# Seven-product (Strassen–Winograd) first expert layer for the wide late slots, with its operand sums kept in spare buffers and its instructions pinned in program order

A Trainium2 kernel in Tile, reviewed for correctness before it was run.

## The reference

~~~python
import numpy as np
import jax
import jax.numpy as jnp
def _softmax(x, axis=-1):
    return jax.nn.softmax(x, axis=axis)
def _gelu(x):
    return jax.nn.gelu(x, approximate=True)
def _silu(x):
    return jax.nn.silu(x)
def _sigmoid(x):
    return jax.nn.sigmoid(x)
def _layernorm(x, axis=-1, eps=1e-05):
    m = jnp.mean(x, axis=axis, keepdims=True)
    v = jnp.var(x, axis=axis, keepdims=True)
    return (x - m) / jnp.sqrt(v + eps)
def _scatter_add(tgt, idx, src, axis=0):
    return tgt.at[idx].add(src)
def _segment_sum(src, seg, n):
    return jax.ops.segment_sum(src, seg, n)
kernel_name = 'mk_flamingo_gated_d1_seqx_r4_717db2'
def setup_inputs(seed: int=0):
    np.random.seed(seed)
    _w = jnp.asarray
    def _rec_inputs():
        import jax
        import jax.numpy as jnp
        _rk = jax.random.key(seed)
        x = -0.0002928 + 1 * jax.random.normal(jax.random.fold_in(_rk, 1), (4, 1024, 256), jnp.float32)
        _lenS = 1024 - jax.random.randint(jax.random.fold_in(_rk, 7), (4,), 0, max(1, 1024 // 4) + 1, jnp.int32)
        _lenS2 = 64 - jax.random.randint(jax.random.fold_in(_rk, 8), (4,), 0, max(1, 64 // 4) + 1, jnp.int32)
        _ctx_1024P = jax.random.normal(jax.random.fold_in(_rk, 11), (4, 16, 256), jnp.float32)
        _ctx_1024c = jax.random.dirichlet(jax.random.fold_in(_rk, 511), 0.3 * jnp.ones((16,), jnp.float32), (4, 64))
        _ctx_1024t = jnp.einsum('bsk,bkd->bsd', _ctx_1024c, _ctx_1024P)
        _ctx_1024t = _ctx_1024t * jax.lax.rsqrt(jnp.mean(jnp.square(_ctx_1024t)) + 1e-12) * 0.953939
        ctx_1024 = -1.39393e-06 + 0.999914 * (_ctx_1024t + 0.3 * jax.random.normal(jax.random.fold_in(_rk, 611), (4, 64, 256), jnp.float32))
        _g = jax.random.normal(jax.random.fold_in(_rk, 9001), (2, 1), jnp.float32)
        _g = jnp.sign(_g) * jnp.maximum(jnp.abs(_g), 1.0) + (_g == 0) * 1.0
        g_xattn = _g[0]
        g_ffn = _g[1]
        return (x, ctx_1024, g_xattn, g_ffn)
    x, ctx_1024, g_xattn, g_ffn = _rec_inputs()
    def _L0_xattn_setup():
        import jax, jax.numpy as jnp
        import numpy as np
        B, L, D_MODEL = (2, 512, 256)
        N_HEADS, D_K = (16, 64)
        key = jax.random.key(seed)
        ks = jax.random.split(key, 8)
        std = float(np.sqrt(2.0 / (D_MODEL + D_K)))
        std_p = float(np.sqrt(1.0 / (N_HEADS * D_K)))
        return {'q': jax.random.normal(ks[0], (B, L, D_MODEL), jnp.float32), 'k': jax.random.normal(ks[1], (B, L, D_MODEL), jnp.float32), 'v': jax.random.normal(ks[2], (B, L, D_MODEL), jnp.float32), 'w_qs': jax.random.normal(ks[3], (N_HEADS, D_MODEL, D_K), jnp.float32) * std, 'w_ks': jax.random.normal(ks[4], (N_HEADS, D_MODEL, D_K), jnp.float32) * std, 'w_vs': jax.random.normal(ks[5], (N_HEADS, D_MODEL, D_K), jnp.float32) * std, 'w_proj': jax.random.normal(ks[6], (D_MODEL, N_HEADS * D_K), jnp.float32) * std_p, 'b_proj': jnp.zeros((D_MODEL,), jnp.float32)}
    _L0_xattn_all = _L0_xattn_setup()
    _L0_xattn_in = {k: v for k, v in _L0_xattn_all.items() if k in ('w_qs', 'w_ks', 'w_vs', 'w_proj', 'b_proj')}
    del _L0_xattn_all
    def _L0_ffn_setup():
        import jax, jax.numpy as jnp
        import numpy as np
        K = 2
        key = jax.random.key(seed)
        k1, k2, k3, k4 = jax.random.split(key, 4)
        B, S, D, E, F = (2, 256, 256, 8, 1024)
        x = jax.random.normal(k1, (B, S, D), dtype=jnp.float32)
        gate_w = jax.random.normal(k2, (E, D), dtype=jnp.float32) * (1.0 / np.sqrt(D))
        w1 = jax.random.normal(k3, (E, D, F), dtype=jnp.float32) * (1.0 / np.sqrt(D))
        w2 = jax.random.normal(k4, (E, F, D), dtype=jnp.float32) * (1.0 / np.sqrt(F))
        return {'x': x, 'gate_w': gate_w, 'w1': w1, 'w2': w2}
    _L0_ffn_all = _L0_ffn_setup()
    _L0_ffn_in = {k: v for k, v in _L0_ffn_all.items() if k in ('gate_w', 'w1', 'w2')}
    del _L0_ffn_all
    return {'x': x, 'ctx_1024': ctx_1024, 'g_xattn': g_xattn, 'g_ffn': g_ffn, 'L0_xattn_w_qs': _L0_xattn_in['w_qs'], 'L0_xattn_w_ks': _L0_xattn_in['w_ks'], 'L0_xattn_w_vs': _L0_xattn_in['w_vs'], 'L0_xattn_w_proj': _L0_xattn_in['w_proj'], 'L0_xattn_b_proj': _L0_xattn_in['b_proj'], 'L0_ffn_gate_w': _L0_ffn_in['gate_w'], 'L0_ffn_w1': _L0_ffn_in['w1'], 'L0_ffn_w2': _L0_ffn_in['w2']}
def reference(x, ctx_1024, g_xattn, g_ffn, L0_xattn_w_qs, L0_xattn_w_ks, L0_xattn_w_vs, L0_xattn_w_proj, L0_xattn_b_proj, L0_ffn_gate_w, L0_ffn_w1, L0_ffn_w2):
    import jax
    import jax.numpy as jnp
    def _L0_xattn_ref(q, k, v, w_qs, w_ks, w_vs, w_proj, b_proj):
        import jax, jax.numpy as jnp
        import numpy as np
        B, L, D_MODEL = (2, 512, 256)
        N_HEADS, D_K = (16, 64)
        qh = jnp.einsum('bld,hdk->hblk', q, w_qs)
        kh = jnp.einsum('bld,hdk->hblk', k, w_ks)
        vh = jnp.einsum('bld,hdk->hblk', v, w_vs)
        attn = jax.nn.softmax(jnp.einsum('hblk,hbmk->hblm', qh, kh), axis=-1)
        out = jnp.einsum('hblm,hbmk->hblk', attn, vh) * qh
        out = out.transpose(1, 2, 0, 3).reshape(q.shape[0], q.shape[1], -1)
        return out @ w_proj.T + b_proj
    def _L0_ffn_ref(x, gate_w, w1, w2):
        import jax, jax.numpy as jnp
        import numpy as np
        K = 2
        D = x.shape[-1]
        xt = x.reshape(-1, D)
        T = xt.shape[0]
        E = gate_w.shape[0]
        logits = jnp.einsum('td,ed->te', xt, gate_w)
        w_topk, sel = jax.lax.top_k(logits, K)
        w_topk = jax.nn.softmax(w_topk.astype(jnp.float32), axis=-1).astype(x.dtype)
        combine = jnp.zeros((T, E), dtype=x.dtype)
        combine = combine.at[jnp.arange(T)[:, None], sel].add(w_topk)
        h = jax.nn.silu(jnp.einsum('td,edf->tef', xt, w1))
        y = jnp.einsum('tef,efd->ted', h, w2)
        out = jnp.einsum('ted,te->td', y, combine)
        return out.reshape(x.shape)
    x = x + jnp.tanh(g_xattn[0]) * _L0_xattn_ref(_layernorm(x, axis=-1), ctx_1024, ctx_1024, L0_xattn_w_qs, L0_xattn_w_ks, L0_xattn_w_vs, L0_xattn_w_proj, L0_xattn_b_proj)
    x = x + jnp.tanh(g_ffn[0]) * _L0_ffn_ref(_layernorm(x, axis=-1), L0_ffn_gate_w, L0_ffn_w1, L0_ffn_w2)
    return x
_drawn_inputs = setup_inputs
def setup_inputs(seed=0):
    import zlib
    import numpy as np
    out = dict(_drawn_inputs(seed))
    spreads = {'L0_xattn_b_proj': (0.0, 0.1)}
    factors = {}
    for name, (base, spread) in spreads.items():
        noise = np.random.default_rng([zlib.crc32(name.encode()), seed]).standard_normal(out[name].shape)
        drawn = base * np.exp(spread * noise) if base else spread * noise
        out[name] = jnp.asarray(drawn.astype(out[name].dtype))
    for name, factor in factors.items():
        out[name] = (out[name] * factor).astype(out[name].dtype)
    return out
~~~

## The kernel before

This version passed the check below.

Parts that the change does not touch are left out, as marked.

~~~python
from contextlib import ExitStack, nullcontext
import concourse.bass as bass
import concourse.tile as tile
from concourse import mybir
from concourse._compat import with_exitstack
from concourse.masks import make_identity
F32 = mybir.dt.float32
I32 = mybir.dt.int32
AF = mybir.ActivationFunctionType
ALU = mybir.AluOpType
AX = mybir.AxisListType
PSUM = bass.MemoryType.PSUM
P = 128
EPS = 1e-5
NOWHERE = 1 << 20
@with_exitstack
def kernel_body(
    ctx: ExitStack,
    tc: tile.TileContext,
    x: bass.AP,
    context: bass.AP,
    g_xattn: bass.AP,
# ... lines 23 to 32 left out
):
    nc = tc.nc
    B, L, D = x.shape
    M = context.shape[1]
    H, _, DK = w_qs.shape
    E, _, F = w1.shape
    assert (D, M, DK, H % 2, F % P) == (256, 64, 64, 0, 0)
    T = 4
    G = T * P
    NG = B * L // G
    GB = L // G
    NP = H // 2
    NC = D // P
    NF = F // P
    N = B * L
    S = 2 * P
    NS = (2 * N + E * (S - 1)) // S
    SPARE = NS - 2 * N // S
    HG = NG // 2
    NA = -(-(2 * HG * G - E * (S - 1)) // S)
    NB = NS - NA
    SIXES, FIVES = 6, 5
    NW = SIXES + FIVES
    OFTEN, RARELY = 20, 22
    HALF = P // 2
    SPAN = N + 6 * HALF
    BEHIND = 12 * S
    Q = 32
    RW = D + 8
    const = ctx.enter_context(tc.tile_pool(name="const", bufs=1))
    blocks = ctx.enter_context(tc.tile_pool(name="blocks", bufs=1))
    shares = {"group": 8, "weight": 7, "hidden": 2}
    soft = ctx.enter_context(tc.tile_pool(name="soft", bufs=2))
    npool = ctx.enter_context(tc.tile_pool(name="n", bufs=3))
    rows = ctx.enter_context(tc.tile_pool(name="rows", bufs=2))
    work = ctx.enter_context(tc.tile_pool(name="work", bufs=3))
    routed = ctx.enter_context(tc.tile_pool(name="routed", bufs=6))
    small = ctx.enter_context(tc.tile_pool(name="small", bufs=3))
    ps2 = ctx.enter_context(tc.tile_pool(name="ps2", bufs=2, space=PSUM))
    ps1 = ctx.enter_context(tc.tile_pool(name="ps1", bufs=4, space=PSUM))
    def block(shape, name, share):
        return blocks.tile(shape, F32, tag=share, bufs=shares[share], name=name)
    def bank(name, spare=False):
        if spare:
            return ps2.tile([P, 2, 512], F32, tag="ps2", name=name)[:, 0]
        return ps1.tile([P, 512], F32, tag="ps1", name=name)
    xf = x.rearrange("b l d -> (b l) d").rearrange("(g t p) d -> g p t d", p=P, t=T)
    of = out.rearrange("b l d -> (b l) d").rearrange("(g t p) d -> g p t d", p=P, t=T)
    ctx_sb = soft.tile([P, NC, D], F32, tag="pr", name="ctx_sb")
# ... lines 82 to 84 left out
    dram = ctx.enter_context(tc.tile_pool(name="dram", bufs=1, space=bass.MemoryType.DRAM))
    table_rows = E * SPAN + BEHIND
    table = dram.tile([table_rows, RW], F32, tag="table", name="table")
    outf = out.rearrange("b l d -> (b l) d")
    kept = [const.tile([P, T * RW], F32, tag=f"x{g}", name=f"x{g}") for g in range(NG)]
# ... lines 90 to 93 left out
    def later(load):
        for first in first_loads:
            tc.add_manual_dep(
# ... lines 97 to 101 left out
        return load
    def load_heads(w, name, queues, share, heads_of):
        t = block([P, NC, H, DK], name, share)
        def load(heads):
# ... lines 106 to 129 left out
    bias = const.tile([P, D], F32, tag="bias", name="bias")
    nc.sync.dma_start(bias, b_proj.partition_broadcast(P))
    tg = const.tile([P, 2], F32, tag="tg", name="tg")
    nc.sync.dma_start(tg[:, 0:1], g_xattn.partition_broadcast(P))
    nc.sync.dma_start(tg[:, 1:2], g_ffn.partition_broadcast(P))
    W = P // T
    gw = const.tile([P, NC, W], F32, tag="gw", name="gw")
# ... lines 137 to 145 left out
    ident = const.tile([P, P], F32, tag="ident", name="ident")
# ... lines 147 to 149 left out
    eps = const.tile([P, 1], F32, tag="eps", name="eps")
    nc.vector.memset(eps, EPS)
    power = const.tile([P, 1], F32, tag="power", name="power")
    nc.vector.memset(power, -0.5)
    before = const.tile([P, E, E], F32, tag="before", name="before")
# ... lines 155 to 157 left out
    earlier = const.tile([P, P], F32, tag="earlier", name="earlier")
# ... lines 159 to 162 left out
    ones = const.tile([P, P], F32, tag="ones", name="ones")
    nc.gpsimd.memset(ones, 1.0)
    start_row = const.tile([P, E], F32, tag="start_row", name="start_row")
    nc.gpsimd.iota(start_row, pattern=[[SPAN, E]], base=0, channel_multiplier=0, allow_small_or_imprecise_dtypes=True)
    token = const.tile([P, N // P], I32, tag="token", name="token")
    nc.gpsimd.iota(token, pattern=[[P, N // P]], base=0, channel_multiplier=1)
    edge = const.tile([1, N // HALF + 1], F32, tag="edge", name="edge")
    nc.gpsimd.iota(edge, pattern=[[HALF, N // HALF + 1]], base=0, channel_multiplier=0, allow_small_or_imprecise_dtypes=True)
    slot_no = const.tile([1, NB], F32, tag="slot_no", name="slot_no")
    nc.gpsimd.iota(slot_no, pattern=[[1, NB]], base=0, channel_multiplier=0, allow_small_or_imprecise_dtypes=True)
    next_expert = const.tile([1, 3 * E], F32, tag="next_expert", name="next_expert")
# ... lines 174 to 176 left out
    second_half = const.tile([P, 1], I32, tag="second_half", name="second_half")
    nc.gpsimd.memset(second_half, 0)
    nc.gpsimd.memset(second_half[HALF:], 1)
    taken = const.tile([P, E], F32, tag="taken", name="taken")
# ... lines 181 to 186 left out
    empty = const.tile([P, RW], F32, tag="empty", name="empty")
# ... lines 188 to 191 left out
    def apart(tensor, dma, part=None, behind=()):
# ... lines 193 to 195 left out
        for writer in writers:
            tc.add_manual_dep(
# ... lines 198 to 204 left out
    def clear(i, n):
# ... lines 206 to 213 left out
        )
    def pinned(instruction, pin=True):
        if pin:
            tc.keep_in_program_order(instruction)
    def ln_stats(groups, name):
        n = len(groups) * T
        mv = small.tile([P, n, 2], F32, tag="mv", name=f"mv_{name}")
        for i in range(n):
            st = small.tile([P, 6], F32, tag="st", name=f"st_{name}_{i}")
# ... lines 223 to 225 left out
        rstd = small.tile([P, n, 1], F32, tag="rstd", name=f"rstd_{name}")
# ... lines 227 to 233 left out
    def ln_norm(g, stats, name):
        mv, rstd = stats[g]
        nT[g] = npool.tile([P, NC, G], F32, tag="nT", name=f"nT_{name}_{g}")
# ... lines 237 to 240 left out
        elif first:
            keep = npool.tile([P, T, D], F32, tag="nT", name=f"keep_{name}_{g}")
        pt = [bank(f"pt_{name}_{g}_{c}", first) for c in range(NC)]
        for t in range(T):
            xn = keep[:, t, :] if keep is not None else work.tile([P, D], F32, tag="xn", name=f"xn_{name}_{g}_{t}")
# ... lines 246 to 262 left out
    def transposed_context():
# ... lines 264 to 272 left out
        ctxT = npool.tile([P, NC, B * M], F32, tag="nT", name="ctxT")
# ... lines 274 to 299 left out
    def values(ctxT):
        n = 512 // P
        for b0 in range(0, B, 2):
            for p0 in range(0, NP, n):
# ... lines 304 to 321 left out
                yield
    def halves(name, share="group"):
        return [block([P, NP // 2, G], f"{name}_{i}", share) for i in range(2)]
    def of_pair(t, p):
# ... lines 326 to 340 left out
    def probabilities(g, t, qT):
        sc = ps2.tile([P, NP // 2, 2, 2, M], F32, tag="ps2", name=f"sc_{g}_{t}")
# ... lines 343 to 351 left out
        mx = small.tile([P, H], F32, tag="mx", name=f"mx_{g}_{t}")
        nc.vector.tensor_reduce(mx, scv, AX.X, ALU.max)
        pr = soft.tile([P, H, M], F32, tag="pr", name=f"pr_{g}_{t}")
# ... lines 355 to 358 left out
        sm = small.tile([P, H], F32, tag="sm", name=f"sm_{g}_{t}")
# ... lines 360 to 365 left out
        return pr
    def transpose_probabilities(g, t, pr, aT):
        prv = pr.rearrange("p (i j) m -> p i (j m)", j=2)
        n = 512 // P
# ... lines 370 to 408 left out
    R = GB * T
    def scores_of(shape, name):
        return small.tile([P] + shape, F32, tag=name.split("_")[0], bufs=1, name=name)
    def logits(g, lg):
# ... lines 413 to 422 left out
        lT = work.tile([P, D], F32, tag="xn", name=f"lT_{g}")[:, :P]
# ... lines 424 to 430 left out
    def route(lg, name):
        cmp = soft.tile([P, 2, R, E, E], F32, tag="pr", name=f"cmp_{name}")
# ... lines 433 to 456 left out
        nc.vector.tensor_scalar(tot, tot, tg[:, 1:2], None, ALU.mult)
        weight = scores_of([R, E], f"weight_{name}")
        nc.vector.tensor_tensor(
            weight, lg, tot.unsqueeze(2).to_broadcast([P, R, E]), ALU.mult
        )
        return rank, weight, chosen, prior
    def place(groups, routing, name):
        rank, weight, chosen, prior = routing
        pr = bank(f"prow_{name}")[:, : R * E]
        nc.tensor.matmul(pr, earlier, chosen.rearrange("p t e -> p (t e)"), start=True, stop=False)
        nc.tensor.matmul(pr, ones, prior.rearrange("p t e -> p (t e)"), start=False, stop=True)
        row = scores_of([R, E], f"row_{name}")
        nc.vector.tensor_tensor(
            row,
            pr.rearrange("p (t e) -> p t e", e=E),
            start_row.unsqueeze(1).to_broadcast([P, R, E]),
            ALU.add,
        )
        of_choice = soft.tile([P, 2, 2, R, E], F32, tag="pr", name=f"of_choice_{name}")
        for k in range(2):
            nc.vector.scalar_tensor_tensor(of_choice[:, k, 0], rank, float(k), row, ALU.is_equal, ALU.mult)
            nc.vector.scalar_tensor_tensor(of_choice[:, k, 1], rank, float(k), weight, ALU.is_equal, ALU.mult)
        found = small.tile([P, 2, 2, R], F32, tag="found", bufs=1, name=f"found_{name}")
        nc.vector.tensor_reduce(found, of_choice, AX.X, ALU.add)
        to_row = routed.tile([P, 2, R], I32, tag="to_row", bufs=B, name=f"to_row_{name}")
# ... lines 482 to 509 left out
    def counts(name):
        pn = bank(f"pn_{name}")[:, :E]
        nc.tensor.matmul(pn, ones, taken, start=True, stop=True)
        count = const.tile([1, E], F32, tag=f"count_{name}", name=f"count_{name}")
        nc.vector.tensor_copy(count, pn[0:1, :])
        return count
    def edges_past(count, step, n, op, name, lowest=0):
        e = count.shape[1]
        full = soft.tile([1, e, n], F32, tag="pr", name=f"full_{name}")
        nc.vector.tensor_tensor(
# ... lines 520 to 524 left out
        past = const.tile([1, e], F32, tag=f"past_{name}", name=f"past_{name}")
        nc.vector.tensor_reduce(past, full, AX.X, ALU.add)
        return past
    def sum_before(slots, name):
        terms = soft.tile([1, E, E], F32, tag="pr", name=f"terms_{name}")
# ... lines 530 to 532 left out
        total = const.tile([1, E], F32, tag=f"total_{name}", name=f"total_{name}")
        nc.vector.tensor_reduce(total, terms, AX.X, ALU.add)
        return total
    def vector(shape, name):
        return const.tile([1] + shape, F32, tag=name, name=name)
    def units_past(of, end, name):
        n, e = of.shape[1], end.shape[1]
        past = soft.tile([1, n, e], F32, tag="pr", name=f"behind_{name}")
        nc.vector.tensor_tensor(
            past,
            of.unsqueeze(2).to_broadcast([1, n, e]),
            end.unsqueeze(1).to_broadcast([1, n, e]),
            ALU.is_ge,
        )
        return past
    def sum_of_past(past, steps, out, name):
        n, e = past.shape[1:]
        terms = soft.tile([1, n, e], F32, tag="pr", name=f"steps_{name}")
        nc.vector.tensor_tensor(terms, past, steps.unsqueeze(1).to_broadcast([1, n, e]), ALU.mult)
        nc.vector.tensor_reduce(out, terms, AX.X, ALU.add)
    def early_table():
        count = counts("a")
        nc.vector.tensor_scalar(count, count, -float(S), None, ALU.add)
        slots = edges_past(count, 4, N // S, ALU.is_ge, "a")
        left = sum_before(slots, "a")
        nc.vector.tensor_scalar(left, left, -1.0, float(NA), ALU.mult, ALU.add)
        nc.vector.tensor_scalar(left, left, 0.0, None, ALU.max)
        nc.vector.tensor_tensor(slots, slots, left, ALU.min)
        end = sum_before(slots, "end_a")
        nc.vector.tensor_tensor(end, end, slots, ALU.add)
        skip = vector([E], "skip_a")
        nc.vector.tensor_scalar(skip, slots, -float(S), float(SPAN), ALU.mult, ALU.add)
        past = units_past(slot_no[:, :NA], end, "a")
        where = vector([2, NA], "where_a")
        nc.vector.tensor_reduce(where[:, 0], past, AX.X, ALU.add)
        nc.vector.tensor_scalar(where[:, 0], where[:, 0], float(E - 1), None, ALU.min)
        sum_of_past(past, skip, where[:, 1], "skip_a")
        nc.vector.scalar_tensor_tensor(
            where[:, 1], slot_no[:, :NA], float(S), where[:, 1], ALU.mult, ALU.add
        )
        table = const.tile([1, 2, NA], I32, tag="table_a", name="table_a")
        nc.vector.tensor_copy(table, where)
        return table, slots
    def late_table(done):
        count = counts("b")
        v = nc.vector
        def total(of, name):
            out = vector([1], name)
            v.tensor_reduce(out, of, AX.X, ALU.add)
            return out
        def granted(wanted, limit, name):
# ... lines 584 to 587 left out
        extra = edges_past(count, 1, N // HALF, ALU.is_gt, "halves")
        scaled = vector([E], "scaled")
        v.tensor_scalar(scaled, extra, float(HALF), None, ALU.mult)
        fours = edges_past(scaled, 4, N // S, ALU.is_ge, "fours", 4)
        v.scalar_tensor_tensor(extra, fours, -4.0, extra, ALU.mult, ALU.add)
        v.tensor_tensor(fours, fours, done, ALU.subtract)
        wanted = vector([E], "wanted")
        v.scalar_tensor_tensor(wanted, fours, -2.0, extra, ALU.mult, ALU.add)
# ... lines 596 to 598 left out
        beyond = total(fours, "beyond")
        v.tensor_scalar(beyond, beyond, -float(OFTEN), None, ALU.add)
        spare = total(extra, "spare")
        room = vector([1], "room")
        v.tensor_scalar(room, spare, -float(HALF), float(HALF * (2 * SIXES + FIVES)), ALU.mult, ALU.add)
        room = edges_past(room, 4, E, ALU.is_ge, "room4", 4)
        v.tensor_tensor(room, room, beyond, ALU.min)
        v.scalar_tensor_tensor(wanted, fours, 2.0, extra, ALU.mult, ALU.subtract)
        v.tensor_scalar(wanted, wanted, 5.5, None, ALU.is_gt)
        fewer = granted(wanted, room, "fewer")
        v.tensor_scalar(spare, spare, -float(2 * SIXES + FIVES), None, ALU.add)
        v.scalar_tensor_tensor(spare, beyond, -1.0, spare, ALU.mult, ALU.min)
        v.tensor_tensor(fours, fours, fewer, ALU.subtract)
        v.scalar_tensor_tensor(extra, fewer, 4.0, extra, ALU.mult, ALU.add)
        v.tensor_scalar(wanted, extra, 3.0, None, ALU.is_equal)
        more = granted(wanted, spare, "more")
        v.tensor_tensor(fours, fours, more, ALU.add)
        v.scalar_tensor_tensor(extra, more, -3.0, extra, ALU.mult, ALU.add)
        v.tensor_scalar(scaled, extra, float(HALF), None, ALU.mult)
        sixes = edges_past(scaled, 2, 4, ALU.is_ge, "sixes", 2)
        fives = vector([E], "fives")
        v.scalar_tensor_tensor(fives, sixes, -2.0, extra, ALU.mult, ALU.add)
        over = total(sixes, "over")
        v.tensor_scalar(over, over, -float(SIXES), None, ALU.add)
        left = total(fives, "left")
        v.tensor_scalar(left, left, -float(FIVES), None, ALU.add)
        v.scalar_tensor_tensor(left, over, -1.0, left, ALU.mult, ALU.min)
        raised = granted(fives, left, "raised")
        v.tensor_tensor(wanted, fours, sixes, ALU.subtract)
        v.tensor_tensor(wanted, wanted, fives, ALU.subtract)
        v.tensor_tensor(wanted, wanted, sixes, ALU.min)
        split = granted(wanted, over, "split")
        v.tensor_tensor(raised, raised, split, ALU.subtract)
        v.tensor_tensor(sixes, sixes, raised, ALU.add)
        v.tensor_tensor(fives, fives, raised, ALU.subtract)
        v.tensor_tensor(fives, fives, split, ALU.add)
        units = vector([3, E], "units")
# ... lines 636 to 638 left out
        v.scalar_tensor_tensor(wanted, units[:, 0], 2.0, units[:, 1], ALU.mult, ALU.add)
        v.tensor_tensor(extra, extra, wanted, ALU.subtract)
        v.scalar_tensor_tensor(fours, extra, 0.0, fours, ALU.is_gt, ALU.add)
        v.scalar_tensor_tensor(fours, extra, 4.0, fours, ALU.is_gt, ALU.add)
        v.tensor_tensor(fours, fours, units[:, 0], ALU.subtract)
        v.tensor_tensor(units[:, 2], fours, units[:, 1], ALU.subtract)
        sizes = (S + 2 * HALF, S + HALF, S)
        start = vector([3 * E + 1], "start")
# ... lines 647 to 653 left out
        skip = vector([3 * E], "skip")
        v.tensor_tensor(skip, start[:, 1:], start[:, : 3 * E], ALU.subtract)
        for k in range(3):
            of = skip[:, k * E : (k + 1) * E]
            v.scalar_tensor_tensor(of, units[:, k], -float(sizes[k]), of, ALU.mult, ALU.add)
        end = vector([3, E], "end")
        for k in range(3):
# ... lines 661 to 664 left out
        in_use = const.tile([1, 1], I32, tag="in_use", name="in_use")
        v.tensor_copy(in_use, end[:, 2, E - 1 :])
        gap = vector([3], "gap")
        v.tensor_tensor(gap[:, 0:1], n_wide, n_six, ALU.subtract)
        v.tensor_scalar(gap[:, 1:2], n_six, -float(SIXES), None, ALU.add)
        v.tensor_scalar(gap[:, 2:3], gap[:, 0:1], float(SIXES), None, ALU.add)
# ... lines 671 to 689 left out
        table = const.tile([1, 3, NB], I32, tag="table_b", name="table_b")
        nc.vector.tensor_copy(table, where)
        return table, in_use
    flat = [t[:, : T * D].rearrange("p (t d) -> p t d", d=D) for t in kept]
    inputs = [flat[g][:, i : i + 2] for i in (0, 2) for g in range(HG - 1)], flat[HG:] + flat[2:HG]
    def places(s):
        late, at = (0, s) if s < NA else (1, s - NA)
        return inputs[late][at % len(inputs[late])][:, : 3 if is_wide(s) else 2]
    issued = []
    def tokens_of(s):
        return HG * G if s < NA else N
    def is_wide(s):
        return NA <= s < NA + NW
    def is_half(s):
        return NA + SIXES <= s < NA + NW
    def number(s, row, top):
        of, i = (tables[0], s) if s < NA else (tables[1], s - NA)
        _, values = nc.values_load_multi_w_load_instructions(
            of[0:1, row, i : i + 1],
            engines=[mybir.EngineType.SP],
            min_val=0,
            max_val=top,
            bass_reorder=False,
        )
        return values[0]
    def behind_loads():
        return tc.issue_after(issued[-1]) if issued else nullcontext()
    def load_tokens(s):
        blocks = 3 if is_wide(s) else 2
        ids = routed.tile([P, 3, 2, 2], F32, tag="ids", name=f"ids_{s}")[:, :blocks]
        xin = places(s)
        parts = [(1, 0, 2), (2, 2, 3)][: blocks - 1]
        behind = ["cleared", "table0"] if s < NA else ["cleared", "table0", "table1"]
        assert entered >= (HG if s < NA else NG) * T * 2
        inq = xin.rearrange("p t (i w) -> p (t i) w", w=D // 4)
        for row, first, last in parts:
            n = HALF if row == 2 and is_half(s) else (last - first) * P
            with behind_loads():
                r = number(s, row, table_rows - n)
            of = table[bass.ds(r, n), :]
            for k, w in enumerate((0, D + 2)):
                for p in range(0, P, min(n, P)):
                    rows_of = slice(p, p + min(n, P))
                    with tc.issue_after(load.ins) if k or p else nullcontext():
                        load = nc.sync.dma_start(
                            ids[rows_of, first:last, k],
                            of[:, w : w + 2].rearrange("(t p) c -> p t c", p=min(n, P)),
                        )
                    apart("table", load, behind=behind)
            for c in range(P // Q):
                with tc.issue_after(load.ins):
                    load = nc.sync.dma_start(
                        inq[c * Q : (c + 1) * Q, first * 4 : first * 4 + n // Q],
                        of[:, 2 + c * (D // 4) : 2 + (c + 1) * (D // 4)].rearrange("(i j) w -> j i w", j=Q),
                    )
                apart("table", load, behind=behind)
            issued[:] = [load.ins]
        return ids, xin
    def load_weights(s):
        with behind_loads():
            e = number(s, 0, E - 1)
        w = s - NA
        share = "weight" if s < NA or w % 2 == 0 else "group"
        a = block([P, NC, F], f"w1_{s}", share)
        nc.sync.dma_start(a, w1[bass.ds(e, 1)].rearrange("o (p c) f -> p (o c) f", p=P))
        b = block([P, NF, D], f"w2_{s}", share)
        issued[:] = [
            nc.sync.dma_start(b, w2[bass.ds(e, 1)].rearrange("o (c p) d -> p (o c) d", p=P)).ins
        ]
        return a, b
    def behind_softmax():
        return tc.issue_after(newest[0]) if newest else nullcontext()
    def behind_sums():
        return tc.issue_after(newest[1]) if newest else nullcontext()
    def transposed(s, xin):
        blocks = xin.shape[1]
        n = S + HALF if is_half(s) else blocks * P
        pool, tag = (rows, "xT") if blocks == 2 else (npool, "nT")
        xT = pool.tile([P, NC, n], F32, tag=tag, name=f"xT_{s}")
        nc.vector.transpose(
            xT.rearrange("p c (i j) -> p i c j", j=Q),
            xin.rearrange("p t (i m c) -> p (t i) c m", c=NC, m=Q)[:, : n // Q],
        )
        return xT
    def hidden(s, a, xT):
        n = xT.shape[2]
        if is_wide(s):
            share = "hidden" if (s - NA) % 2 == 0 else "group"
            hT = [block([P, NF // 2, n], f"hT_{s}_{i}", share) for i in range(2)]
        else:
            hT = [block([P, NF, n], f"hT_{s}", "hidden")]
        per_tile = NF // len(hT)
        step = 4 if attention_ends and not is_wide(s) else 2
        for f0 in range(0, NF, step):
            if not attention_ends:
                ph = bank(f"ph_{s}_{f0}").rearrange("p (i n) -> p i n", i=2)
            elif is_wide(s):
                ph = ps2.tile([P, 2, 512], F32, tag="ps2", name=f"ph_{s}_{f0}")[:, :, :n]
            else:
                ph = ps2.tile([P, step, n], F32, tag="ps2", name=f"ph_{s}_{f0}")
            for i in range(step):
                f = f0 + i
                for c in range(NC):
                    nc.tensor.matmul(
                        ph[:, i, :],
                        a[:, c, f * P : (f + 1) * P],
                        xT[:, c, :],
                        start=(c == 0),
                        stop=(c == NC - 1),
                    )
            f1 = f0 % per_tile
            nc.scalar.activation(hT[f0 // per_tile][:, f1 : f1 + step, :], ph, AF.Silu)
            yield hT
    attention_ends = False
    def by_quarters(s):
        return NA <= s < NA + OFTEN - 2
    def quarter_sums(s, b, hT):
        half = [hT[0][:, : NF // 2], hT[0][:, NF // 2 :]] if len(hT) == 1 else hT
        h = [[half[f][:, :, t * P : (t + 1) * P] for f in range(2)] for t in range(2)]
        w = [[b[:, f * NF // 2 : (f + 1) * NF // 2, d * P : (d + 1) * P] for d in range(2)] for f in range(2)]
        sh = block([P, 4, NF // 2, P], f"sh_{s}", "weight")
        sw = block([P, 4, NF // 2, P], f"sw_{s}", "weight")
        for out_, in0, in1, op in (
            (sh[:, 0], h[1][0], h[1][1], ALU.add),
            (sh[:, 1], sh[:, 0], h[0][0], ALU.subtract),
            (sh[:, 2], h[0][0], h[1][0], ALU.subtract),
            (sh[:, 3], h[0][1], sh[:, 1], ALU.subtract),
            (sw[:, 0], w[0][1], w[0][0], ALU.subtract),
            (sw[:, 1], w[1][1], sw[:, 0], ALU.subtract),
            (sw[:, 2], w[1][1], w[0][1], ALU.subtract),
            (sw[:, 3], w[1][0], sw[:, 1], ALU.subtract),
        ):
            nc.vector.tensor_tensor(out_, in0, in1, op)
        return h, w, sh, sw
    def pair_of_blocks(s, ids, y, sums, scatter):
        h, w, sh, sw = sums
        weight = [ids[:, t, 0, 0:1] for t in range(2)]
        scaled = [work.tile([P, D], F32, tag="xn", name=f"q_{s}_{i}") for i in range(2)]
        plain, other = (t.rearrange("p (t d) -> p t d", d=P) for t in scaled)
        out_of = [[y[:, t, d * P : (d + 1) * P] for d in range(2)] for t in range(2)]
        def product(to, left, right, onto=False):
            for f in range(NF // 2):
                nc.tensor.matmul(
                    to,
                    left[:, f, :],
                    right[:, f, :],
                    start=not onto and f == 0,
                    stop=f == NF // 2 - 1,
                    skip_group_check=onto,
                )
        def weighted(to, of, t, plus):
            nc.vector.scalar_tensor_tensor(to, of, weight[t], plus, ALU.mult, ALU.add)
        q = [bank(f"q_{s}_{i}")[:, :P] for i in range(4)]
        product(q[0], h[0][0], w[0][0])
        for t in range(2):
            nc.scalar.activation(plain[:, t], q[0], AF.Copy, scale=weight[t])
        product(q[1], sh[:, 1], sw[:, 1])
        for t in range(2):
            weighted(plain[:, t], q[1], t, plain[:, t])
        product(q[2], sh[:, 2], sw[:, 2])
        weighted(other[:, 1], q[2], 1, plain[:, 1])
        product(q[3], sh[:, 0], sw[:, 0])
        weighted(out_of[1][1], q[3], 1, other[:, 1])
        yield
        product(q[0], h[0][1], w[1][0], True)
        nc.scalar.activation(out_of[0][0], q[0], AF.Copy, scale=weight[0])
        product(q[2], h[1][1], sw[:, 3], True)
        weighted(out_of[1][0], q[2], 1, plain[:, 1])
        scatter(1)
        product(q[3], sh[:, 3], w[1][1], True)
        weighted(out_of[0][1], q[3], 0, plain[:, 0])
        scatter(0)
        yield
    def combine(s, ids, b, y, hT, sums):
        blocks = ids.shape[1]
        n = tokens_of(s)
        of_rows = ids.bitcast(I32)
# ... lines 867 to 875 left out
        behind = [f"slot{s - 1}"] if s else ["out0"]
        if s == NA:
            behind.append("out1")
        gathered = None
        if s == NA + OFTEN - 1:
            gathered = flat[0]
            for t in range(blocks):
                gather = nc.gpsimd.indirect_dma_start(
                    out=gathered[:, t],
                    out_offset=None,
                    in_=outf[:n],
                    in_offset=bass.IndirectOffsetOnAxis(ap=of_rows[:, t, 0, 1:2], axis=0),
                    bounds_check=n - 1,
                    oob_is_err=False,
                )
                apart("out", gather, behind=behind)
        def width(t):
            return D // 2 if t == 2 and is_half(s) else D
        def scatter(t):
            w = width(t)
            rows_of = n * D // w
            with behind_softmax():
                rows_added = nc.gpsimd.indirect_dma_start(
                    out=outf.rearrange("n (h d) -> (n h) d", d=w)[:rows_of],
                    out_offset=bass.IndirectOffsetOnAxis(ap=of_rows[:, t, 0, 1:2], axis=0),
                    in_=y[:, t, :w],
                    in_offset=None,
                    bounds_check=rows_of - 1,
                    oob_is_err=False,
                    compute_op=ALU.bypass if gathered is not None else ALU.add,
                )
            apart("out", rows_added, f"slot{s}", behind=behind)
        def add(t):
            weight = ids[:, t, 0, 0:1]
            if gathered is None:
                nc.vector.tensor_scalar(y[:, t, : width(t)], py[t], weight, None, ALU.mult)
            else:
                nc.vector.scalar_tensor_tensor(y[:, t], py[t], weight, gathered[:, t], ALU.mult, ALU.add)
            scatter(t)
        each = attention_ends
        per_tile = NF // len(hT)
        alone = range(blocks)
        if sums:
            yield from pair_of_blocks(s, ids, y, sums, scatter)
            alone = range(2, blocks)
        if attention_ends:
            py = {t: bank(f"py_{s}_{t}")[:, : width(t)] for t in alone}
        else:
            both = bank(f"py_{s}").rearrange("p (t d) -> p t d", d=D)
            py = [both[:, t, :] for t in range(blocks)]
        for t in alone:
            w = width(t)
            m = P * w // D
            for f in range(NF):
                for i in range(D // w):
                    nc.tensor.matmul(
                        py[t][i * m : (i + 1) * m],
                        hT[f // per_tile][:, f % per_tile, t * P : t * P + m],
                        b[:, f, i * w : (i + 1) * w],
                        start=(f == 0),
                        stop=(f == NF - 1),
                    )
            if each:
                add(t)
            yield
        if not each:
            for t in range(blocks):
                add(t)
    tables = []
    def run_slots(slots):
        ahead = 3
        issued.clear()
        tokens, weights = {}, {}
        def load(s):
            if s in slots:
                weights[s] = load_weights(s)
        def load_next(s):
            if s in slots:
                tokens[s] = load_tokens(s)
        for s in slots[:ahead]:
            load(s)
            load_next(s)
        load_next(slots[0] + ahead)
        yield
        yield
        xT = transposed(slots[0], tokens[slots[0]][1])
        yield
        pending = None
        for s in slots:
            a, b = weights.pop(s)
            ids, xin = tokens.pop(s)
            if s == slots[-1] and pending:
                yield from combine(*pending)
                pending = None
            for hT in hidden(s, a, xT):
                yield
            if s + 1 in slots:
                xT = transposed(s + 1, tokens[s + 1][1])
                yield
            if pending:
                yield from combine(*pending)
            pending = (s, ids, b, xin, hT, quarter_sums(s, b, hT) if by_quarters(s) else None)
            load(s + ahead)
            load_next(s + ahead + 1)
        yield from combine(*pending)
    idle = bank("idle")
    for i in range(12):
        pinned(nc.tensor.transpose(idle[:, i % T * P : (i % T + 1) * P], ident, ident))
    ctxT = transposed_context()
    pk = {p0: keys(ctxT, p0) for p0 in (0, 2)}
    stats = ln_stats([0], "a0")
    ln_norm(0, stats, "a")
    for p0 in (0, 2):
        place_keys(p0, pk[p0])
    for p0 in (4, 6):
        place_keys(p0, keys(ctxT, p0))
    stats = ln_stats(list(range(1, GB)), "a1")
    pending_values = values(ctxT)
    held = {}
    def finish(g, step):
        qT, aT = held[g]
        if step >= 2:
            project(g, qT, (step - 2) * 2)
    def leave(g):
        apart("out", nc.scalar.dma_start(of[g], xg[g]), f"out{g // HG}")
    second = {}
    entered = 0
    done = in_use = None
    def after(g, step):
        nonlocal entered
        groups = list(range(g - GB + 1, g + 1))
        if step == 0:
# ... lines 1008 to 1018 left out
        if step >= 4:
            if step == 4:
                weigh(groups, second["places"])
            first, last = min(6 * (step - 4), 2 * R), min(6 * (step - 3), 2 * R)
            with behind_softmax():
                for i in range(first, last):
                    enter(groups, second["places"], i // R, [i % R])
            entered += last - first
    def placing(g):
        nonlocal done, in_use
        second["places"] = place(list(range(g - GB + 1, g + 1)), second["routing"], f"{g}")
        if g == HG - 1:
            of_slots, done = early_table()
            tables.append(of_slots)
        elif g == NG - 1:
            of_slots, in_use = late_table(done)
            tables.append(of_slots)
    slots = run_slots(range(NA + OFTEN))
    pieces = {HG + 2: (0, 0, 1, 1), HG + 3: (3, 3, 2, 2), HG + 4: (3, 3, 3, 3)}
    last = None
# ... lines 1039 to 1049 left out
    for g in range(NG + 1):
        attention_ends = g == NG
        if g < NG:
            qT, aT = qTs[g], halves(f"aT_{g}", "hidden" if g % 2 and g + 1 < NG else "group")
            held[g] = (qT, aT)
        for h in parts[g]:
            if h == len(qTs):
                qTs.append(halves(f"qT_{h}"))
        for t in range(T):
            if t == 0 and g >= 2:
                leave(g - 2)
            if g < NG:
                pr = probabilities(g, t, qT)
            if last:
                transpose_probabilities(*last)
# ... lines 1065 to 1069 left out
            for q in range(NP // 2):
                if g and t == 1:
                    attend(g - 1, range(2 * q, 2 * q + 2), *held[g - 1])
                for h, p in asked[q : q + 1] if q + 1 < NP // 2 else asked[q:]:
                    queries(h, qTs[h], [p])
            if 0 <= g - 1 < NG:
                finish(g - 1, t)
            last = (g, t, pr, aT) if g < NG else None
            if g == 0:
                for _ in range(value_parts[t]):
                    next(pending_values)
            if behind >= 0:
                after(ends, behind)
            if g == 0 and t == 1:
                tc.keep_in_program_order(nc.scalar.activation(tg, tg, AF.Tanh))
                tc.keep_in_program_order(
# ... lines 1086 to 1089 left out
            if g + 2 < NG:
                if t == 0 and (g + 2) % GB == 0:
                    stats = ln_stats(list(range(g + 2, g + 2 + GB)), f"a{g + 2}")
                elif t == 2:
# ... lines 1094 to 1109 left out
    _, used = nc.values_load_multi_w_load_instructions(
        in_use[0:1, 0:1], min_val=0, max_val=NB, bass_reorder=False
    )
    with tc.If(used[0] > OFTEN):
        for _ in run_slots(range(NA + OFTEN, NA + RARELY)):
            pass
        with tc.If(used[0] > RARELY):
            for _ in run_slots(range(NA + RARELY, NS)):
                pass
_INS = [
# ... lines 1120 to 1122 left out
_TRANSPOSED = {"L0_xattn_w_proj", "L0_ffn_gate_w"}
_OUTS = [((4, 1024, 256), "float32")]
def kernel(**inputs):
# ... lines 1126 to 1129 left out
    from concourse.bass_utils import run_bass_kernel_spmd as _run
    nc = _bacc.Bacc("TRN2", target_bir_lowering=False, num_devices=1)
    arrays, args = {}, []
    for name in _INS:
# ... lines 1134 to 1136 left out
        args.append(nc.dram_tensor(f"in_{name}_dram", a.shape, _mybir.dt.from_np(a.dtype), kind="ExternalInput").ap())
    for i, (shape, dtype) in enumerate(_OUTS):
        dt = _mybir.dt.from_np(_np.dtype(dtype))
        args.append(nc.dram_tensor(f"out_{i}_dram", shape, dt, kind="ExternalOutput").ap())
# ... lines 1141 to 1145 left out
~~~

## The change

The eleven wide slots (384 or 320 tokens) now compute the first expert layer from seven quarter products instead of eight. Sums of weight quarters go into a "weight" block and sums of token quarters into `kept[0]` and `kept[1]`, alternating by slot, because the late slots no longer load tokens there. The sums for slot s+1 are made right after its tokens are transposed, one slot ahead of use. The second layer of the wide slots returns to plain products, and the new instructions are pinned so the engines follow the intended interleaving.

~~~diff
--- before.py
+++ after.py
@@ -765,12 +765,13 @@
         blocks = xin.shape[1]
         n = S + HALF if is_half(s) else blocks * P
         pool, tag = (rows, "xT") if blocks == 2 else (npool, "nT")
         xT = pool.tile([P, NC, n], F32, tag=tag, name=f"xT_{s}")
-        nc.vector.transpose(
+        turn = nc.vector.transpose(
             xT.rearrange("p c (i j) -> p i c j", j=Q),
             xin.rearrange("p t (i m c) -> p (t i) c m", c=NC, m=Q)[:, : n // Q],
         )
+        pinned(turn, in_order)
         return xT
     def hidden(s, a, xT):
         n = xT.shape[2]
         if is_wide(s):
@@ -799,11 +800,76 @@
                     )
             f1 = f0 % per_tile
             nc.scalar.activation(hT[f0 // per_tile][:, f1 : f1 + step, :], ph, AF.Silu)
             yield hT
-    attention_ends = False
+    attention_ends = in_order = False
+    def first_sums(s, a, xT):
+        half = NF // 2 * P
+        sa = block([P, 4, half], f"sa_{s}", "weight")
+        w = [[a[:, c, f * half : (f + 1) * half] for c in range(NC)] for f in range(2)]
+        h = xT.shape[2] // 2
+        sx = kept[s % 2][:, : 4 * h].rearrange("p (q n) -> p q n", n=h)
+        x = [[xT[:, c, t * h : (t + 1) * h] for t in range(2)] for c in range(NC)]
+        for out_, in0, in1, op in (
+            (sa[:, 0], w[1][0], w[1][1], ALU.add),
+            (sa[:, 1], sa[:, 0], w[0][0], ALU.subtract),
+            (sx[:, 0], x[0][1], x[0][0], ALU.subtract),
+            (sx[:, 1], x[1][1], sx[:, 0], ALU.subtract),
+            (sa[:, 2], w[0][0], w[1][0], ALU.subtract),
+            (sx[:, 2], x[1][1], x[0][1], ALU.subtract),
+            (sa[:, 3], w[0][1], sa[:, 1], ALU.subtract),
+            (sx[:, 3], x[1][0], sx[:, 1], ALU.subtract),
+        ):
+            pinned(nc.vector.tensor_tensor(out_, in0, in1, op), in_order)
+        return w, x, sa, sx
+    def hidden_by_quarters(s, n, sums):
+        w, x, sa, sx = sums
+        h = n // 2
+        share = "hidden" if (s - NA) % 2 == 0 else "group"
+        hT = [block([P, NF // 2, n], f"hT_{s}_{i}", share) for i in range(2)]
+        per = 2
+        for f0 in range(0, NF // 2, per):
+            banks = [ps2.tile([P, 2, 512], F32, tag="ps2", name=f"ph_{s}_{f0}_{i}") for i in range(2)]
+            q = [banks[i // 2][:, i % 2, : per * h].rearrange("p (f n) -> p f n", n=h) for i in range(4)]
+            u = soft.tile([P, 2, per * h], F32, tag="pr", name=f"u_{s}_{f0}")
+            u2, u3 = (u[:, i].rearrange("p (f n) -> p f n", n=h) for i in range(2))
+            to = [[hT[f][:, f0 : f0 + per, t * h : (t + 1) * h] for t in range(2)] for f in range(2)]
+            def product(to, left, right, onto=False):
+                for f in range(per):
+                    pinned(
+                        nc.tensor.matmul(
+                            to[:, f, :],
+                            left[:, (f0 + f) * P : (f0 + f + 1) * P],
+                            right,
+                            start=not onto and f == 0,
+                            stop=True,
+                            skip_group_check=onto or f > 0,
+                        )
+                    )
+            def plus(to, of, other):
+                pinned(nc.vector.tensor_tensor(to, of, other, ALU.add))
+            def leave_hidden(f, t, of=None):
+                pinned(nc.scalar.activation(to[f][t], to[f][t] if of is None else of, AF.Silu))
+            product(q[0], w[0][0], x[0][0])
+            pinned(nc.scalar.copy(u2, q[0]))
+            product(q[1], sa[:, 1], sx[:, 1])
+            plus(u2, q[1], u2)
+            product(q[2], sa[:, 2], sx[:, 2])
+            plus(u3, q[2], u2)
+            product(q[3], sa[:, 0], sx[:, 0])
+            plus(to[1][1], q[3], u3)
+            leave_hidden(1, 1)
+            product(q[0], w[0][1], x[1][0], True)
+            leave_hidden(0, 0, q[0])
+            product(q[2], w[1][1], sx[:, 3], True)
+            plus(to[1][0], q[2], u2)
+            leave_hidden(1, 0)
+            product(q[3], sa[:, 3], x[1][1], True)
+            plus(to[0][1], q[3], u2)
+            leave_hidden(0, 1)
+            yield hT
     def by_quarters(s):
-        return NA <= s < NA + OFTEN - 2
+        return NA + NW <= s < NA + OFTEN - 2
     def quarter_sums(s, b, hT):
         half = [hT[0][:, : NF // 2], hT[0][:, NF // 2 :]] if len(hT) == 1 else hT
         h = [[half[f][:, :, t * P : (t + 1) * P] for f in range(2)] for t in range(2)]
         w = [[b[:, f * NF // 2 : (f + 1) * NF // 2, d * P : (d + 1) * P] for d in range(2)] for f in range(2)]
@@ -907,9 +973,10 @@
             apart("out", rows_added, f"slot{s}", behind=behind)
         def add(t):
             weight = ids[:, t, 0, 0:1]
             if gathered is None:
-                nc.vector.tensor_scalar(y[:, t, : width(t)], py[t], weight, None, ALU.mult)
+                scaled = nc.vector.tensor_scalar(y[:, t, : width(t)], py[t], weight, None, ALU.mult)
+                pinned(scaled, in_order)
             else:
                 nc.vector.scalar_tensor_tensor(y[:, t], py[t], weight, gathered[:, t], ALU.mult, ALU.add)
             scatter(t)
         each = attention_ends
@@ -927,23 +994,25 @@
             w = width(t)
             m = P * w // D
             for f in range(NF):
                 for i in range(D // w):
-                    nc.tensor.matmul(
+                    product = nc.tensor.matmul(
                         py[t][i * m : (i + 1) * m],
                         hT[f // per_tile][:, f % per_tile, t * P : t * P + m],
                         b[:, f, i * w : (i + 1) * w],
                         start=(f == 0),
                         stop=(f == NF - 1),
                     )
+                    pinned(product, in_order)
             if each:
                 add(t)
             yield
         if not each:
             for t in range(blocks):
                 add(t)
     tables = []
     def run_slots(slots):
+        nonlocal in_order
         ahead = 3
         issued.clear()
         tokens, weights = {}, {}
         def load(s):
@@ -959,19 +1028,23 @@
         yield
         yield
         xT = transposed(slots[0], tokens[slots[0]][1])
         yield
-        pending = None
+        pending = first = None
         for s in slots:
+            in_order = is_wide(s)
             a, b = weights.pop(s)
             ids, xin = tokens.pop(s)
             if s == slots[-1] and pending:
                 yield from combine(*pending)
                 pending = None
-            for hT in hidden(s, a, xT):
+            for hT in hidden_by_quarters(s, xT.shape[2], first) if first else hidden(s, a, xT):
                 yield
+            first = None
             if s + 1 in slots:
                 xT = transposed(s + 1, tokens[s + 1][1])
+                if is_wide(s + 1):
+                    first = first_sums(s + 1, weights[s + 1][0], xT)
                 yield
             if pending:
                 yield from combine(*pending)
             pending = (s, ids, b, xin, hT, quarter_sums(s, b, hT) if by_quarters(s) else None)
~~~

## The check

The check is the build for the chip, then a run in the instruction-level simulator with its race detector on. The run must end, and the outputs must be finite and agree with the reference within bounds. The ways it can end:

A. it passes
B. a data race: two accesses to the same memory (SBUF, PSUM or DRAM) that nothing orders, a PSUM bank conflict among them
C. a semaphore race: a wait that different increments can meet, or an increment or clear that is not ordered with a wait and can change what the wait sees
D. deadlock or hang: instructions wait on each other for ever, whether the build finds the cycle, the simulator stops, or the run times out
E. NaN or inf turns up in an output or on the way
F. wrong values: finite, but they differ from the reference by more than the check allows
G. a read of memory that was never written or still holds another tile's data, or an access out of bounds
H. the build refuses the kernel: no space, an operand or instruction that the hardware rules do not allow, or a check of the builder such as low-precision accumulation
I. the chip stops the program with an error

## The review, before the run

Sizes: NA = 9, NW = 11, OFTEN = 20. Slots 9–14 have n = 384 (h = 192) and slots 15–19 have n = 320 (h = 160).

**Algebra.** S1..S4 are `sa[:, 0..3]`, and T1, T2, T3 and B21−T2 are `sx[:, 0..3]`. U2 = q0+q1 and U3 = U2+q2. The four results are C22 = U3+q3, C11 = q0+P2, C21 = U2+(q2+P4) and C12 = U2+(q3+P3). This is Winograd's form with the right signs.

**PSUM.** Each `q[i]` has its own bank, with 2·192 = 384 ≤ 512 columns. Only f = 0 sets `start`, which clears the whole bank's written-bits (the Trainium skill, "PSUM — Partial Sum Buffer"). The f = 1 columns therefore overwrite, and the `onto` products accumulate. `scalar.copy(u2, q[0])` is ordered before the second product into q[0]. Each `plus` has one PSUM input. Two ps2 tiles per `f0` fit bufs=2, and three `py` banks fit ps1's four.

**Slots of tag "weight" (7).** At `sa_9` the live tiles are b7, b8, a9, b9 and sa_9, which is five. After combine(7) and the load of slot 11 there are six. Around slots 20–25, with `sh`/`sw`, the count also reaches six. `sa` is 2048 floats, the same as the other blocks. `u` (768 floats) fits the "pr" slot.

**Pinning.** Program order itself satisfies every slot limit, so keeping that order adds no cycle. `nonlocal in_order` is legal, and `in_order` is false again from slot 20.

**Yields.** A wide slot now yields twice in the first layer instead of four times. Wide slots run only after attention ends. The driver lines are hidden, so a small risk remains.

**Home of `sx`: the place that deserves the least trust.** It is `kept[s % 2][:, : 4 * h]`. Late slots load into `flat[HG:] + flat[2:HG]`, so they avoid kept[0] and kept[1]. Early slots use `flat[g][:, i : i + 2] for i in (0, 2) for g in range(HG - 1)`, which is kept[0..2], and each place is also that slot's output `y`. `pending = (s, ids, b, xin, ...)` hands `xin` to `combine` as `y`.

Trace of iteration s = 8:
- `hidden(8)` runs while pending is slot 7.
- `transposed(9)` runs, then `first_sums(9)` writes kept[9 % 2] = kept[1], columns 0–767.
- Only then does `yield from combine(*pending)` run for slot 7. Its `y` is `inputs[0][7 % 6]` = `flat[1][:, 0:2]`, which is kept[1] columns 0–511. `add(t)` writes 256 columns there for each of t = 0 and 1.
- Iteration 9 runs `hidden_by_quarters(9)`, which reads `sx` from kept[1].

Slot 7's results therefore replace `sx[:, 0]` (0–191), `sx[:, 1]` (192–383) and columns 384–511 of `sx[:, 2]`. Only `sx[:, 3]` (576–767) is whole, and it was computed from the correct T2.

Tile orders these accesses as the code states them: sum write, then `y` write, then matmul read. There is no race and no unwritten read, and the values stay finite. They are the wrong operand. q1 = S2·T2 is garbage, so U2 is wrong, and three of the four quarters of slot 9's hidden layer are wrong. C11 alone survives.

The preactivation error is of order one or more. Slot 9 is a wide slot of 384 token-expert pairs, and the late slots are nearly full (5888 pairs for 6208 places). The outputs of several hundred tokens are visibly off.

**Other slots.** `first_sums(10)` writes kept[0], and combine(8), which follows it, writes flat[2]. Slot 6's `y` in kept[0] was combined in iteration 7, and its scatter is an ordinary tracked read. From slot 11 on, the combine that follows writes flat[2] or later. `gathered = flat[0]` comes at slot 28, after the last `sx`. Only slot 9 is hit.

**Numerics.** One level of Winograd in fp32 is harmless.

Chances: A 7%, B 2%, C 1%, D 4%, E 1%, F 81%, G 1%, H 3%, I 0%.

Forecast: F

## The result

The version deadlocked.

~~~text
DeadlockException: Deadlock detected!
Tile hT_9_0_4267 (needed by I-4287, InstActivation from kernel.py::851) is waiting for a slot of tag 'hidden' of pool 'blocks' (bufs=2); all of that tag's slots are held by hT_8_4160, hT_9_1_4268.
Tile ph_9_2_0_4296 (needed by I-4299, InstMatmult from kernel.py::839) is waiting for a slot of tag 'ps2' of pool 'ps2' (bufs=2); all of that tag's slots are held by ph_9_0_0_4269, ph_9_0_1_4270.
If the tiles on a line above must be live at the same time, raise bufs= for their tag or give some of them another tag.
  line 1214, in kernel: with _tile.TileContext(nc) as tc:
~~~

## The repair

A later version passed the same check. Against the failing version:

~~~diff
--- before.py
+++ after.py
@@ -801,36 +801,36 @@
             f1 = f0 % per_tile
             nc.scalar.activation(hT[f0 // per_tile][:, f1 : f1 + step, :], ph, AF.Silu)
             yield hT
     attention_ends = in_order = False
     def first_sums(s, a, xT):
         half = NF // 2 * P
         sa = block([P, 4, half], f"sa_{s}", "weight")
         w = [[a[:, c, f * half : (f + 1) * half] for c in range(NC)] for f in range(2)]
         h = xT.shape[2] // 2
-        sx = kept[s % 2][:, : 4 * h].rearrange("p (q n) -> p q n", n=h)
+        sx = kept[(s + 1) % 2][:, : 4 * h].rearrange("p (q n) -> p q n", n=h)
         x = [[xT[:, c, t * h : (t + 1) * h] for t in range(2)] for c in range(NC)]
         for out_, in0, in1, op in (
             (sa[:, 0], w[1][0], w[1][1], ALU.add),
             (sa[:, 1], sa[:, 0], w[0][0], ALU.subtract),
             (sx[:, 0], x[0][1], x[0][0], ALU.subtract),
             (sx[:, 1], x[1][1], sx[:, 0], ALU.subtract),
             (sa[:, 2], w[0][0], w[1][0], ALU.subtract),
             (sx[:, 2], x[1][1], x[0][1], ALU.subtract),
             (sa[:, 3], w[0][1], sa[:, 1], ALU.subtract),
             (sx[:, 3], x[1][0], sx[:, 1], ALU.subtract),
         ):
             pinned(nc.vector.tensor_tensor(out_, in0, in1, op), in_order)
         return w, x, sa, sx
     def hidden_by_quarters(s, n, sums):
         w, x, sa, sx = sums
         h = n // 2
-        share = "hidden" if (s - NA) % 2 == 0 else "group"
+        share = "hidden" if s > NA and (s - NA) % 2 == 0 else "group"
         hT = [block([P, NF // 2, n], f"hT_{s}_{i}", share) for i in range(2)]
         per = 2
         for f0 in range(0, NF // 2, per):
             banks = [ps2.tile([P, 2, 512], F32, tag="ps2", name=f"ph_{s}_{f0}_{i}") for i in range(2)]
             q = [banks[i // 2][:, i % 2, : per * h].rearrange("p (f n) -> p f n", n=h) for i in range(4)]
             u = soft.tile([P, 2, per * h], F32, tag="pr", name=f"u_{s}_{f0}")
             u2, u3 = (u[:, i].rearrange("p (f n) -> p f n", n=h) for i in range(2))
             to = [[hT[f][:, f0 : f0 + per, t * h : (t + 1) * h] for t in range(2)] for f in range(2)]
             def product(to, left, right, onto=False):
~~~

## Which parts matter

Each of these was run through the same check:

- only the part of the repair at lines 810 to 810 (from `sx = kept[s % 2][:, : 4 * h].rearrange("p (q n) -> p q n", n=h)`) of the failing version: deadlocked, as before
- only the part of the repair at lines 827 to 827 (from `share = "hidden" if (s - NA) % 2 == 0 else "group"`) of the failing version: gave wrong values ("output 0 (4, 1024, 256): relative error 8.082e-02 (under 2e-2 is asked for); farthest at (3, 22, 189): -3.9332597255706787 for -1.0678495168685913")

## Why

**Two faults.** The build reports the first. The other gives wrong values once the first is gone.

**The deadlock, in code order.** With NA = 9, slot 8 is the last narrow slot before slot 9, the first wide one.

- Trip s = 8 writes hT_8 through `hT = [block([P, NF, n], f"hT_{s}", "hidden")]`. It goes into `pending`, and its reader `combine(8)` is emitted only in trip s = 9.
- Trip s = 9 first runs `hidden_by_quarters`. Since (9 − 9) % 2 is 0, `share = "hidden" if (s - NA) % 2 == 0 else "group"` asks for two more "hidden" tiles.
- Only after that does trip s = 9 reach `yield from combine(*pending)` for slot 8, which reads hT_8 last.

Three "hidden" tiles must therefore be live in code order, and `shares` gives the tag 2.

In the first pass (f0 = 0), `plus(to[1][1], q[3], u3)` is the first write to hT_9_1 and takes the second slot. `leave_hidden(0, 0, q[0])` is the first write to hT_9_0 and finds none. That is the activation at line 851, with hT_8 and hT_9_1 as holders.

The stuck activation also reads q[0], so ph_9_0_0 stays held. ph_9_0_1 stays held because `plus(to[0][1], q[3], u2)` reads q[3] and writes hT_9_0. The f0 = 2 matmul therefore cannot get ph_9_2_0, the second line of the message.

The change closes the ring with pins. The new layer's matmuls are always pinned. `in_order = is_wide(s)` is True in trip 9, so `pinned(product, in_order)` also pins the matmuls of `combine(8)`, behind those of f0 = 2. The matmuls that would free hT_8 stand behind matmuls that wait on hT_8's slot.

**Why the earlier version built.** Its wide path had the same share rule, hence the same three tiles for two slots. Its `combine` matmuls were not pinned, so slot 8's could run before hT_9_1 took a slot. Its layer also first wrote hT_9_1 at f0 = 4, whereas the new one writes both tiles in its first pass, with matmuls that need ps2 still to come. The repaired version still has such a place: hT_19 takes two "hidden" slots and hT_20 asks for one before `combine(19)`. There `in_order` is False, and it builds.

**The repair.** The line at 827 cures the deadlock. `s > NA and` sends slot 9's two tiles to "group". The printed code gives that tag a peak of 8 in trip 10: a10, b10, a12, b12 and two tiles each of hT_9 and hT_10. That is exactly its 8 slots. The part run confirms it: with this line alone the version no longer deadlocks.

The line at 810 has nothing to do with the deadlock; alone it deadlocked as before. It cures the second fault. `first_sums(9)` put `sx` in kept[1]; then `combine(7)` wrote its y to flat[1][:, 0:2], because 7 % 6 = 1; then slot 9's matmuls read `sx`. With only line 827 repaired, the check gave relative error 8.082e-02. `kept[(s + 1) % 2]` moves slot 9's sums to kept[0], and slot 10's to kept[1] after `combine(7)` is done.

**Not settled.** The code behind `tc.keep_in_program_order` is not shown, so its exact edges are inferred from its name and the message. Dropping only the pin on the `combine` matmuls might also have built; not run.

## On a chip

The deadlock is found while the kernel is built, at `with _tile.TileContext(nc) as tc:`, so no program reaches a chip; this rests on the tool message. The overwritten `sx` would give wrong numbers on a chip as well, since by the code the stated order itself puts slot 7's results over slot 9's sums; no chip run is shown.

## The review in hindsight

The review chose F and gave D 4%. The step that went wrong is: "Program order itself satisfies every slot limit, so keeping that order adds no cycle." Before it the review had counted the slots of "weight", ps2 and ps1 and checked one size against "pr", but never counted "hidden", the tag of the tiles the new function writes for slot 9.

Three printed lines held the count: `"hidden": 2` in `shares`, the narrow branch `hT = [block([P, NF, n], f"hT_{s}", "hidden")]`, and the new `share` line. At the change from slot 8 to slot 9 they give hT_8 plus two tiles. With `combine(8)` emitted after `hidden_by_quarters(9)` and now pinned, that is three tiles for two slots. That the earlier version lived with the same three was no comfort, because in code order three do not fit two slots: it relied on a reordering that the new code, with its pins, no longer allowed.

The trace of `sx` was right. The run with only line 827 repaired failed with wrong values, and the line at 810 removes the overlap the review had found. It was a real fault of this version, but it lay behind the build failure.

## What to carry to other kernels

When a change pins instructions into program order, recount every tag in that order, including tags whose share rule did not change: code that built before may have relied on a later reader running early to free a slot. Count at the seams, where one kind of trip hands over to another, because a rule that alternates safely among its own kind can oversubscribe beside its neighbour. One fault found does not end the search; here a slot cycle and an overwritten operand sat together, and each line of the repair cured only one.
